# A change to a kernel

A Trainium2 kernel in raw Bass. Each change is traced through the code before it is run; then its result is given, and at the end why.

## The inputs

From the reference program:

~~~python
kernel_name = 'mk_flamingo_gated_d1_seqx_r8_4a3276'
~~~

The reference program's inputs, by name, type and shape:

~~~text
x: float32 [8, 128, 256]
ctx_2048: float32 [8, 128, 256]
g_xattn: float32 [1]
g_ffn: float32 [1]
L0_xattn_wq: float32 [256, 256]
L0_xattn_bq: float32 [256]
L0_xattn_wkv: float32 [512, 256]
L0_xattn_bkv: float32 [512]
L0_xattn_wp: float32 [256, 256]
L0_xattn_bp: float32 [256]
L0_ffn_gate_weight: float32 [64, 256]
L0_ffn_Wg: float32 [64, 176, 256]
L0_ffn_Wu: float32 [64, 176, 256]
L0_ffn_Wd: float32 [64, 256, 176]
L0_ffn_Sg: float32 [352, 256]
L0_ffn_Su: float32 [352, 256]
L0_ffn_Sd: float32 [256, 352]
~~~

## The kernel

This version passes the check below. Parts that the changes do not touch are left out, as marked.

~~~python
import concourse.bass as bass
from concourse import mybir
from contextlib import ExitStack
import numpy as np
P = 128
TILES, TOK, D = 8, 128, 256
T = TILES * TOK
HALF = T // 2
KC = D // P
HEADS, DH = 16, 16
VW = 32
ROWG = 4
HPC = HEADS // KC
EXPERTS, GROUPS, TOPG, TOPK = 64, 8, 3, 6
GSIZE = EXPERTS // GROUPS
CAP = 96
M = 176
MR = M - P
WG = 2 * M
ODD_AT = 64
MAINW = KC * WG + D
# ... lines 22 to 30 stand in the diff
NORM2 = ((0, 4), (4, 7), (7, 8))
H_BANK = (0, 1, 4, 5)
V_BANK = (4, 6, 7, 4)
UNIT_BUF = 4
ST_BANK = 2
Y_BANK = (7,) * (TILES - 2) + (5, 5)
RING = 8
# ... lines 38 to 46 stand in the diff
MARK, CHOSEN = 1.0, 2.0
SCALE = 1.0 / float(np.sqrt(DH))
def gated_block(nc, a, out):
    f32, bf16, u32 = mybir.dt.float32, mybir.dt.bfloat16, mybir.dt.uint32
    ALU, ACT, AX = mybir.AluOpType, mybir.ActivationFunctionType, mybir.AxisListType
    ctx = ExitStack()
    with ctx:
        def sb(name, shape, dt=f32):
            return ctx.enter_context(nc.sbuf_tensor(name, shape, dt))
        def sem(name):
            return ctx.enter_context(nc.semaphore(name))
# ... lines 58 to 64 stand in the diff
                at[0] += n
                return arena[0:parts, at[0] - n:at[0]]
            return cut
        stream = sb("stream", [P, 20 * T])
        cut = carver(stream)
        cut(20 * T - 10 * T)
        kEO = cut(KC * TILES * 2 * TOK).rearrange("p (c b j t) -> p c b j t", c=KC, b=TILES, j=2)
        qT = cut(KC * T).rearrange("p (c t) -> p c t", c=KC)
        probs = [cut(HEADS * TOK) for _ in range(2)]
        cut = carver(stream)
        wmain, wrem = [], []
        for _ in range(2):
            wmain += [cut(MAINW) for _ in range(RING)]
# ... lines 78 to 84 stand in the diff
        w_rows, w_fix = [cut(4 * D).rearrange("p (c h) -> p c h", c=4) for _ in range(2)]
        wkv = cut(KC * 2 * D).rearrange("p (k h) -> p k h", k=KC)
        vpad = cut(TILES * HEADS * VW).rearrange("p (b h e) -> p b h e", b=TILES, h=HEADS)
        headsT = [cut(4 * TOK) for _ in range(2)]
        cut = carver(scratch)
        sact = cut(3 * T)
        sgate = [cut(512) for _ in range(2)]
        key, key2 = [cut(HALF) for _ in range(2)]
        lists = cut(2 * EXPERTS, CAP)
        first, once = [cut(CAP, CAP) for _ in range(2)]
        slots = cut(EXPERTS, CAP)
        cut(T - 3 * EXPERTS - 2 * CAP)
        overT = cut(T, EXPERTS)
        logit, pexp, over = [cut(TILES * EXPERTS).rearrange("p (b e) -> p b e", b=TILES) for _ in range(3)]
        eout = cut(TILES * (EXPERTS + 8 - TOPK)).rearrange("p (b e) -> p b e", b=TILES)
        sup = [cut(512) for _ in range(2)]
        cut = carver(scratch)
        orow = [cut(D, CAP) for _ in range(OBUF)]
        gxT = [cut(KC * CAP).rearrange("p (k t) -> p k t", k=KC) for _ in range(2)]
# ... lines 104 to 116 stand in the diff
        wqT = sb("wqT", [P, KC, D])
        wpT = sb("wpT", [P, KC, D], bf16)
# ... lines 119 to 124 left out
        negmaxT = [sb(f"negmaxT{i}", [P, TOK], bf16) for i in range(2)]
        pick = sb("pick", [P, HEADS], bf16)
        kbias = sb("kbias", [P, KC, 2])
        rden = sb("rden", [P, 2, HEADS])
        ident = sb("ident", [P, P])
# ... lines 130 to 139 stand in the diff
        mv = sb("mv", [P, TILES, 2])
        veps = sb("veps", [P, TILES])
# ... lines 142 to 166 left out
        gout = sb("gout", [P, TILES, GROUPS + 8 - TOPG])
        gcap = sb("gcap", [P, TILES, GROUPS])
# ... lines 169 to 178 stand in the diff
        sgu = sb("sgu", [P, KC, 2, MS])
        sdn = sb("sdn", [P, 3, D])
        gw = [sb(f"gw{i}", [CAP, 1]) for i in range(4)]
        psum = ctx.enter_context(nc.psum_tensor("psum", [P, 8, 512], f32))
        bank = [psum[:, i] for i in range(8)]
        got_x, got_x2, got_w, got_w2, got_ctx, got_ctx2, got_kv, got_small, got_const, got_gate, got_tokv, got_shared, got_reverse = [
            sem(n) for n in ("got_x", "got_x2", "got_w", "got_w2", "got_ctx", "got_ctx2", "got_kv", "got_small", "got_const", "got_gate",
                             "got_tokv", "got_shared", "got_reverse")]
        got_main = [sem(f"got_main{r}") for r in range(2 * RING)]
# ... lines 188 to 198 stand in the diff
            sem(n) for n in ("mv_done", "bn_done", "bn2_done", "veps_done", "rstd_done", "nmr_done", "xn_done")]
        xq_done, xqT_psum, xqT_done = sem("xq_done"), sem("xqT_psum"), sem("xqT_done")
        w_done, w_psum, wT_done = sem("w_done"), sem("w_psum"), sem("wT_done")
        unit_psum, unit_done, odd_done, kbias_done = [sem(n) for n in ("unit_psum", "unit_done", "odd_done", "kbias_done")]
        v_psum, v_done = sem("v_psum"), sem("v_done")
        vpad_zero, headsT_done, heads_psum = sem("vpad_zero"), sem("headsT_done"), sem("heads_psum")
        s_psum, max_done, split_done, nm_psum, nm_done, st_psum, exp_done, pv_psum, norm_done, oq_done, att_chain, ors_done, round_done = [
            sem(n) for n in ("s_psum", "max_done", "split_done", "nm_psum", "nm_done", "st_psum", "exp_done",
                             "pv_psum", "norm_done", "oq_done", "att_chain", "ors_done", "round_done")]
        oT_psum, oT_done, y_psum, y1_done, x2_done = [
            sem(n) for n in ("oT_psum", "oT_done", "y_psum", "y1_done", "x2_done")]
        h_done, hT_psum, hT_done, logit_psum, shift_done, pexp_done = [
            sem(n) for n in ("h_done", "hT_psum", "hT_done", "logit_psum", "shift_done", "pexp_done")]
# ... lines 212 to 218 stand in the diff
        sg_psum, sgate_done, sact_done, sd_psum, base_done = [
            sem(n) for n in ("sg_psum", "sgate_done", "sact_done", "sd_psum", "base_done")]
# ... lines 221 to 229 stand in the diff
        def rem_slot(j):
            return j if j < PAIRS else PAIRS + j % PAIRS
        units = [("k", 0, 0), ("k", 1, 0), ("q", 0, 0), ("q", 1, 0), ("k", 0, 1), ("k", 1, 1), ("q", 0, 1), ("q", 1, 1)]
        token_rows = lambda t, n: t.rearrange("(a p) h -> p a h", p=P)[:, n]
        block = ctx.enter_context(nc.Block())
        @block.sync
        def _(sp):
            sp.dma_start(x[:, 0:4], a["x"][:, 0:4]).then_inc(got_x, 16)
            sp.dma_start(x[:, 4:8], a["x"][:, 4:8]).then_inc(got_x2, 16)
            sp.dma_start(w_rows[:, 0:2], a["w_rows"][:, 0:2]).then_inc(got_w, 16)
            sp.dma_start(wkv[:, :, 0:D], a["wkv"][:, :, 0:D]).then_inc(got_kv, 16)
            sp.dma_start(ctxT[:, :, 0:512], a["ctxT"][:, :, 0:512]).then_inc(got_ctx, 16)
            sp.dma_start(ctxT[:, :, 512:T], a["ctxT"][:, :, 512:T]).then_inc(got_ctx2, 16)
            sp.dma_start(w_rows[:, 2:4], a["w_rows"][:, 2:4]).then_inc(got_w2, 16)
            sp.dma_start(wkv[:, :, D:2 * D], a["wkv"][:, :, D:2 * D]).then_inc(got_w2, 16)
            sp.dma_start(gateT[:], a["gateT"]).then_inc(got_gate, 16)
            sp.dma_start(reverse[:], a["reverse"]).then_inc(got_reverse, 16)
            sp.wait_ge(pool_set, 1)
            sp.dma_start(table[T:ROWS].rearrange("(p a) h -> p (a h)", p=P), zeros[:]).then_inc(table_out, 16)
            sp.dma_start(sgu[:], a["sgu"]).then_inc(got_shared, 16)
            sp.dma_start(sdn[:, 0:2], a["sdn"][0:2 * P].rearrange("(c p) h -> p c h", p=P)).then_inc(got_shared, 16)
            sp.dma_start(sdn[0:SCH[2][1], 2], a["sdn"][2 * P:MS]).then_inc(got_shared, 16)
            def load(e, r):
                sp.dma_start(wmain[r], a["wmain"][e]).then_inc(got_main[r], 16)
            def load_rem(j, r):
                sp.dma_start(wrem[r], a["wrem"][j]).then_inc(got_rem[r], 16)
            for e in range(RING):
# ... lines 257 to 262 stand in the diff
            for e in range(RING, 2 * RING):
                load(e, e)
                if e % 2:
                    load_rem(e // 2, e // 2)
            for b in range(0, TILES, 2):
                sp.wait_ge(wrow_done, 1 + b // 4)
                for n in (b, b + 1):
                    sp.dma_start(table[P * n:P * n + P], rows[:, n]).then_inc(table_out, 16)
            with sp.Fori(0, LAPS) as lap:
                for r in range(RING):
                    if r % 2 == 0:
                        sp.wait_ge(down_psum, lap * PAIRS + (PAIRS + r // 2 + 1))
                        sp.nop(nofuse=True)
                    e = bass.ds(lap * RING + (2 * RING + r), 1)
                    load_from = a["wmain"][e].squeeze(0)
                    sp.dma_start(wmain[RING + r], load_from).then_inc(got_main[RING + r], 16)
# ... lines 279 to 295 stand in the diff
            g.memset(zeros[:], 0.0).then_inc(pool_set, 1)
            g.memset(vpad, 0.0).then_inc(vpad_zero, 1)
            pool.wait_ge(vpad_zero, 1)
            g.memset(vpad[:, :, :, DH:DH + 1], 1.0).then_inc(vpad_zero, 1)
            g.memset(neghalf[:], -0.5).then_inc(pool_set, 1)
            g.memset(onesb[:], 1.0).then_inc(pool_set, 1)
            g.memset(onesf[:], 1.0).then_inc(pool_set, 1)
            for i in range(2):
                g.memset(negmaxT[i][:], 0.0).then_inc(pool_set, 1)
            g.memset(gbest[:], MARK).then_inc(pool_set, 1)
            g.memset(gtop[:], MARK).then_inc(pool_set, 1)
            g.memset(cand[:], MARK).then_inc(pool_set, 1)
            g.memset(etop[:], MARK).then_inc(pool_set, 1)
            pool.wait_ge(veps_done, 1)
            pool.wait_ge(pool_set, 2)
            g.tensor_tensor(rstd[:], veps[:], neghalf[:], ALU.pow).then_inc(rstd_done, 1)
# ... lines 312 to 317 stand in the diff
                g.tensor_tensor(x[:, b], x[:, b], bvp[:, 1], ALU.add).then_inc(xp_done, 1)
            def residual(m):
                pool.wait_ge(y1_done, m + 1)
                g.tensor_tensor(x[:, m], xq[:, m], x[:, m], ALU.add).then_inc(x2_done, 1)
            def heads_to_int(b):
                pool.wait_ge(ors_done, b + 1)
                g.tensor_scalar(xn[:, b], xq[:, b], ors[:, b:b + 1], ROUND, ALU.mult, ALU.add).then_inc(round_done, 1)
                pool.wait_ge(round_done, b + 1)
                g.tensor_scalar(oq[:, b], xn[:, b], ROUND, None, ALU.subtract).then_inc(oq_done, 1)
            def norm2_rstd(i):
                n = slice(*NORM2[i])
# ... lines 329 to 331 left out
            for b in range(1, TILES):
                if b >= 3:
                    residual(b - 3)
# ... lines 335 to 347 stand in the diff
            residual(TILES - 1)
            norm2_rstd(2)
            def shared_hidden(u):
# ... lines 351 to 354 left out
                g.tensor_tensor(sact[0:n, c * T + 512 * h:c * T + 512 * h + 512], sgate[u % 2][0:n], sup[u % 2][0:n], ALU.mult).then_inc(sact_done, 1)
            for u in range(3):
                shared_hidden(u)
            for i, t in enumerate((first, once)):
# ... lines 359 to 384 stand in the diff
                    pool.wait_ge(gw_done, e + 1)
                    gather(e + GBUF)
# ... lines 387 to 389 left out
        def _(act):
            s = nc.scalar
            act.dma_start(bqk[:], a["bqk"]).then_inc(got_small, 16)
            act.dma_start(gates[:], a["gates"].broadcast_to([P, 2])).then_inc(got_small, 16)
            for i, t in enumerate((ident, before)):
                act.dma_start(t[:], a["consts"][:, P * i:P * i + P]).then_inc(got_const, 16)
            act.dma_start(slotc[:], a["consts"][:, 2 * P:]).then_inc(got_const, 16)
            for i in range(2):
                act.dma_start(bvp[:, i], a["bvp"][i:i + 1].broadcast_to([P, D])).then_inc(got_small, 16)
            def unit_out(u):
# ... lines 400 to 403 left out
                else:
                    s.activation(kEO[:, c, 4 * half:4 * half + 4, 0], bank[u % UNIT_BUF].rearrange("p (b t) -> p b t", b=4), ACT.Identity,
                                 bias=kbias[:, c, 0:1], scale=parity[:, 0:1]).then_inc(unit_done, 1)
            def normalise(b):
                s.activation(xn[:, b], x[:, b], ACT.Identity, bias=nmr[:, b:b + 1], scale=rstd[:, b:b + 1]).then_inc(xn_done, 1)
            def xq_across(j):
                act.wait_ge(xqT_psum, j + 1)
                s.activation(xqT[:, :, 256 * j:256 * j + 256], bank[6 + j % 2][:].rearrange("p (k t) -> p k t", k=KC), ACT.Copy).then_inc(xqT_done, 1)
# ... lines 412 to 422 left out
            s.activation(wqT[:].rearrange("p k (c o) -> p c k o", c=2), bank[4].rearrange("p (c k o) -> p c k o", c=2, k=KC), ACT.Copy).then_inc(wT_done, 1)
# ... lines 424 to 433 left out
            s.activation(wpT[:].rearrange("p k (c o) -> p c k o", c=2), bank[5][:, 0:256].bitcast(bf16).rearrange("p (c k o) -> p c k o", c=2, k=KC), ACT.Copy).then_inc(wT_done, 1)
            def negmax_across(b):
# ... lines 436 to 438 left out
                s.activation(negmaxT[b % 2][:], bank[7][:, 256:256 + TOK // 2].bitcast(bf16), ACT.Copy).then_inc(nm_done, 1)
            def heads_out(b):
# ... lines 441 to 443 left out
                s.activation(headsT[b % 2], bank[6], ACT.Copy).then_inc(headsT_done, 1)
            def heads_row(m):
                act.wait_ge(oT_psum, m + 1)
                s.activation(oT[m % 2][:], bank[6][:, 0:TOK].bitcast(bf16).rearrange("p (k t) -> p k t", k=KC), ACT.Copy).then_inc(oT_done, 1)
            def second_norm(b):
                s.activation(rows[:, b, 0:D], x[:, b], ACT.Identity, bias=nmr[:, b:b + 1], scale=rstd[:, b:b + 1]).then_inc(h_done, 1)
            def h_across(j):
                act.wait_ge(hT_psum, j + 1)
                s.activation(hT[:, :, 256 * j:256 * j + 256], bank[H_BANK[j]][:].rearrange("p (k t) -> p k t", k=KC), ACT.Copy).then_inc(hT_done, 1)
            def silu_gate(u):
                act.wait_ge(sg_psum, u + 1)
                if u >= 2:
                    act.wait_ge(sact_done, u - 1)
                n = SCH[u % 3][1]
                s.activation(sgate[u % 2][0:n], bank[2 * (u % 2)][0:n], ACT.Silu).then_inc(sgate_done, 1)
                s.activation(sup[u % 2][0:n], bank[2 * (u % 2) + 1][0:n], ACT.Copy).then_inc(sup_done, 1)
# ... lines 460 to 466 left out
            act.wait_ge(pool_set, 6)
# ... lines 468 to 498 left out
            h_across(3)
            exponentials(1)
# ... lines 501 to 508 stand in the diff
            for j in range(2):
                act.wait_ge(overT_psum, j + 1)
                s.activation(overT[:, 512 * j:512 * j + 512], bank[7][0:EXPERTS], ACT.Copy).then_inc(overT_done, 1)
# ... lines 512 to 515 left out
            def remainder(e, r):
                rows_at = ODD_AT * (r % 2)
                act.wait_ge(hidT_psum, e + 1)
# ... lines 519 to 527 stand in the diff
                if q:
                    remainder(j * 2 - 1, 2 * q - 1)
                silu_of(j * 2 + 1, 2 * q + 1)
                remainder(j * 2, 2 * q)
                if q:
                    rows_out(j - 1, q - 1, free)
# ... lines 534 to 540 left out
        def _(dve):
            v = nc.vector
            chain = [0]
            def link(ins):
                chain[0] += 1
                ins.then_inc(dve_chain, 1)
                dve.wait_ge(dve_chain, chain[0])
            def odd_out(u):
                what, c, half = units[u]
                dve.wait_ge(unit_done, u + 1)
                v.tensor_scalar(kEO[:, c, 4 * half:4 * half + 4, 1], bank[u % UNIT_BUF].rearrange("p (b t) -> p b t", b=4),
                                parity[:, 1:2], kbias[:, c, 1:2], ALU.mult, ALU.add).then_inc(odd_done, 1)
            def stats(b, done):
                v.bn_stats(stat[:, b], x[:, b]).then_inc(done, 1)
            def norm_scalars(done, base, meanwhile=lambda: None):
# ... lines 556 to 558 left out
                link(i)
                v.tensor_scalar(veps[:], mv[:, :, 1], EPS, None, ALU.add).then_inc(veps_done, 1)
                meanwhile()
                dve.wait_ge(rstd_done, base)
                v.scalar_tensor_tensor(out=nmr[:], in0=mv[:, :, 0], scalar=-1.0, in1=rstd[:], op0=ALU.mult, op1=ALU.mult).then_inc(nmr_done, 1)
            def fix_weights(i):
                link(v.tensor_reduce(wamax[:, i:i + 2], w_rows[:, i:i + 2], AX.X, ALU.max, apply_absolute_value=True))
                link(v.tensor_scalar(wsc[:, i:i + 2], wamax[:, i:i + 2], 1.0 / 127.0, 1e-8, ALU.mult, ALU.max))
                link(v.reciprocal(wrs[:, i:i + 2], wsc[:, i:i + 2]))
                for j in (i, i + 1):
                    last = v.tensor_scalar(w_fix[:, j], w_rows[:, j], wrs[:, j:j + 1], ROUND, ALU.mult, ALU.add)
                link(last)
            def wq_fixed():
                dve.wait_ge(got_w, 16)
                fix_weights(0)
                for i in range(2):
                    v.tensor_scalar(w_rows[:, i], w_fix[:, i], ROUND, wsc[:, i:i + 1], ALU.subtract, ALU.mult).then_inc(w_done, 1)
# ... lines 576 to 584 left out
            def quantise(half):
                for b in range(4 * half, 4 * half + 4):
                    i = v.tensor_scalar(xn[:, b], xn[:, b], qrs[:, b:b + 1], ROUND, ALU.mult, ALU.add)
                    if b % 2:
                        link(i)
                        for n in (b - 1, b):
                            v.tensor_scalar(xq[:, n], xn[:, n], ROUND, qsc[:, n:n + 1], ALU.subtract, ALU.mult).then_inc(xq_done, 1)
# ... lines 592 to 598 left out
            def values_of(j):
                dve.wait_ge(v_psum, j + 1)
                for b in (2 * j, 2 * j + 1):
                    v.tensor_tensor(vpad[:, b, :, 0:DH], bank[V_BANK[j]][:, D * (b % 2):D * (b % 2) + D].rearrange("p (h d) -> p h d", h=HEADS),
                                    bvp[:, 0].rearrange("p (h d) -> p h d", h=HEADS), ALU.add).then_inc(v_done, 1)
            dve.wait_ge(got_small, 64)
            dve.wait_ge(got_const, 48)
            v.tensor_tensor(kbias[:], bqk[:, 2:4].unsqueeze(2).broadcast_to([P, KC, 2]), parity.unsqueeze(1).broadcast_to([P, KC, 2]), ALU.mult).then_inc(kbias_done, 1)
            v.tensor_reduce(pick[:], ident[:].rearrange("p (i h) -> p h i", h=HEADS), AX.X, ALU.max).then_inc(consts_b, 1)
# ... lines 608 to 615 left out
            v.tensor_scalar(bvp[:, 1], bvp[:, 1], tg[:, 0:1], None, ALU.mult).then_inc(tbp_done, 1)
# ... lines 617 to 621 left out
            for i in range(2):
                v.tensor_scalar(wp_int[:, i], w_fix[:, 2 + i], ROUND, None, ALU.subtract).then_inc(w_done, 1)
                v.tensor_scalar(wdiag[:, i], ident[:], wsc[:, 2 + i:3 + i], None, ALU.mult).then_inc(w_done, 1)
# ... lines 625 to 627 left out
            def maximum(b, i):
                dve.wait_ge(s_psum, b + 1)
                v.tensor_reduce(rowmax[:, b % 2, HPC * i:HPC * (i + 1)].rearrange("p (r n) -> p r n", r=2),
                                psum[:, 2 * i:2 * i + 2].rearrange("p r (n m) -> p r n m", m=TOK), AX.X, ALU.max).then_inc(max_done, 1)
            def split_max(b):
# ... lines 633 to 635 left out
                v.tensor_scalar(negmax[:, u, :, 0:HEADS], four_times, -1.0, None, ALU.mult).then_inc(split_done, 1)
                dve.wait_ge(split_done, 2 * b + 1)
                v.scalar_tensor_tensor(out=negmax[:, u, :, HEADS:2 * HEADS], in0=four_times, scalar=-1.0, in1=negmax[:, u, :, 0:HEADS],
                                       op0=ALU.mult, op1=ALU.subtract).then_inc(split_done, 1)
# ... lines 640 to 642 left out
            def heads_normalised(b, u):
# ... lines 644 to 646 left out
                v.tensor_tensor(xq_flat[:, bass.ds(b * D, D)].rearrange("p (h d) -> p h d", h=HEADS), heads_out[:, :, 0:DH],
                                rden[:, u].unsqueeze(2).broadcast_to([P, HEADS, DH]), ALU.mult).then_inc(norm_done, 1)
            def heads_scale(b):
                one = bass.ds(b, 1)
                dve.wait_ge(norm_done, b + 1)
                v.tensor_reduce(oamax[:, one], xq_flat[:, bass.ds(b * D, D)], AX.X, ALU.max, apply_absolute_value=True).then_inc(att_chain, 1)
                dve.wait_ge(att_chain, STEPS * b + 2)
                v.tensor_scalar(osc[:, one], oamax[:, one], 1.0 / 127.0, 1e-8, ALU.mult, ALU.max).then_inc(att_chain, 1)
# ... lines 655 to 660 left out
            def project(m):
                dve.wait_ge(y_psum, m + 1)
                v.scalar_tensor_tensor(out=xq_flat[:, bass.ds(m * D, D)], in0=bank[Y_BANK[m]][:, 0:D], scalar=osc[:, bass.ds(m, 1)],
                                       in1=wscale[:], op0=ALU.mult, op1=ALU.mult).then_inc(y1_done, 1)
            def stats2(m):
                dve.wait_ge(x2_done, m + 1)
                v.bn_stats(stat_flat[:, bass.ds(m * 6, 6)], x_flat[:, bass.ds(m * D, D)]).then_inc(bn2_done, 1)
            def norm2_veps(i):
# ... lines 669 to 673 left out
                v.tensor_scalar(veps[:, n], mv[:, n, 1], EPS, None, ALU.add).then_inc(veps_done, 1)
            def norm2_nmr(i):
                n = slice(*NORM2[i])
                dve.wait_ge(rstd_done, 2 + i)
                v.scalar_tensor_tensor(out=nmr[:, n], in0=mv[:, n, 0], scalar=-1.0, in1=rstd[:, n], op0=ALU.mult, op1=ALU.mult).then_inc(nmr_done, 1)
# ... lines 679 to 703 left out
            def best_experts(half):
# ... lines 705 to 712 left out
                v.tensor_scalar(sel[:, n], eout[:, n, 0:EXPERTS], CHOSEN, None, ALU.is_equal).then_inc(sel_done, 1)
            def weights(half):
# ... lines 715 to 719 left out
                v.scalar_tensor_tensor(out=rows[:, n, D:ROW], in0=eout[:, n, 0:EXPERTS], scalar=CHOSEN, in1=pexp[:, n],
                                       op0=ALU.is_equal, op1=ALU.mult).then_inc(wrow_done, 1)
# ... lines 722 to 745 left out
            v.tensor_scalar(wscale[:], bank[5][:, 256:512], tg[:, 0:1], None, ALU.mult).then_inc(wT_done, 1)
# ... lines 747 to 756 left out
            v.tensor_scalar(xn[:, b], xq[:, b], ors[:, b:b + 1], ROUND, ALU.mult, ALU.add).then_inc(round_done, 1)
            dve.wait_ge(round_done, b + 1)
            v.tensor_scalar(oq[:, b], xn[:, b], ROUND, None, ALU.subtract).then_inc(oq_done, 1)
            dve.wait_ge(pool_set, 10)
# ... lines 761 to 775 left out
            best_groups(1)
            candidates(1)
# ... lines 778 to 786 stand in the diff
                if 8 * r + 8 < CAP:
                    link(v.match_replace(key, order[:, 8 * r:8 * r + 8], key, 0.0))
            def add_shared(j):
                dve.wait_ge(sd_psum, SD_ORDER.index(j) + 1)
                for b in (2 * j, 2 * j + 1):
                    v.scalar_tensor_tensor(out=x[:, b], in0=bank[SD_BANK[j]][:, D * (b % 2):D * (b % 2) + D], scalar=tg[:, 1:2],
                                           in1=x[:, b], op0=ALU.mult, op1=ALU.add).then_inc(base_done, 1)
# ... lines 794 to 796 left out
            v.scalar_tensor_tensor(out=over, in0=pos_bank, scalar=CAP - 1.0, in1=rows[:, :, D:ROW], op0=ALU.is_ge, op1=ALU.mult).then_inc(over_done, 1)
            for r in range(1, CAP // 8):
                round_(r)
# ... lines 800 to 806 stand in the diff
            v.tensor_copy(lists, bank[7][0:CAP, 0:2 * EXPERTS]).then_inc(lists_done, 1)
            dve.wait_ge(slot_psum, 1)
            choice, other = [bank[7][0:CAP, 256 + EXPERTS * i:256 + EXPERTS * (i + 1)] for i in range(2)]
# ... lines 810 to 820 stand in the diff
                dve.wait_ge(gT_psum, e + 1)
                v.tensor_copy(gxT[r % 2], bank[r % 2][:, 0:KC * CAP].rearrange("p (k t) -> p k t", k=KC)).then_inc(gxT_done, 1)
            def token_weights(e, r):
                v.tensor_scalar(gw[r % 4][:], gx[r % GBUF][:, bass.ds(e + D, 1)], slotc[0:CAP, 0:1], slotc[0:CAP, 1:2], ALU.mult, ALU.add).then_inc(gw_done, 1)
            def hidden(e, r):
                dve.wait_ge(silu_done, e + 1)
                dve.wait_ge(gw_done, e + 1)
                v.scalar_tensor_tensor(out=hid[r % 2], in0=silu[r % 2], scalar=gw[r % 4][:], in1=bank[2 + r % 2][0:CAP, M:2 * M],
                                       op0=ALU.mult, op1=ALU.mult).then_inc(hid_done, 1)
# ... lines 830 to 851 left out
            for j in range(FIRST):
                pair(j, j, True)
# ... lines 854 to 871 stand in the diff
            def unit(u):
                what, c, h = units[u]
# ... lines 874 to 887 left out
            def xq_across(j):
# ... lines 889 to 891 left out
                for k in range(KC):
                    for b in (2 * j, 2 * j + 1):
                        last = t.transpose(bank[6 + j % 2][:, 256 * k + P * (b % 2):256 * k + P * (b % 2) + P], xq[:, b, P * k:P * k + P], ident[:])
# ... lines 895 to 901 left out
            for c in range(2):
                for k in range(KC):
                    last = t.transpose(bank[4][:, 256 * c + P * k:256 * c + P * k + P], w_rows[:, c, P * k:P * k + P], ident[:])
# ... lines 905 to 979 left out
            def negmax_across(b):
# ... lines 981 to 983 left out
                t.transpose(bank[7][:, 256:256 + TOK // 2].bitcast(bf16), negmax[:, b % 2].rearrange("p r h -> p (r h)"), identb[:]).then_inc(nm_psum, 1)
# ... lines 985 to 1014 left out
            pe.wait_ge(pool_set, 4)
# ... lines 1016 to 1021 left out
            def h_across(j):
                pe.wait_ge(h_done, 2 * j + 2)
                for k in range(KC):
                    for b in (2 * j, 2 * j + 1):
                        last = t.transpose(bank[H_BANK[j]][:, 256 * k + P * (b % 2):256 * k + P * (b % 2) + P], rows[:, b, P * k:P * k + P], ident[:])
# ... lines 1027 to 1063 left out
            pe.wait_ge(y1_done, TILES)
            logits(2)
            h_across(3)
# ... lines 1067 to 1072 stand in the diff
                half = b // 4
                last = t.transpose(selT[EXPERTS * half:EXPERTS * (half + 1), P * (b % 4):P * (b % 4) + P], sel[:, b], identb[:])
            last.then_inc(selT_psum, 1)
            for b in range(TILES):
                dst = bank[6][:, EXPERTS * b:EXPERTS * b + EXPERTS]
                for c in range(b):
# ... lines 1079 to 1084 stand in the diff
                        last = t.matmul(bank[SD_BANK[j]][:, D * (b % 2):D * (b % 2) + D], sact[0:n, c * T + P * b:c * T + P * b + P], sdn[0:n, c], start=(c == 0), stop=(c == 2))
                last.then_inc(sd_psum, 1)
            shared_up(2, (1,))
            shared_up(3)
            shared_up(4)
            pe.wait_ge(over_done, 1)
# ... lines 1091 to 1104 stand in the diff
            t.transpose(bank[7][0:CAP, 0:2 * EXPERTS], order[:], ident[:]).then_inc(lists_psum, 1)
            pe.wait_ge(lists_done, 1)
# ... lines 1107 to 1109 left out
            for i, (w, src, w_last, src_last) in enumerate(((first, of_first, once, of_second), (reverse[:], of_second, once, of_first))):
# ... lines 1111 to 1114 left out
            pe.wait_ge(sact_done, 6)
            shared_down(3)
            shared_down(2)
            def rows_across(e, r, times):
                pe.wait_ge(got_rows[r % GBUF], times * 16 + 16 * (r // GBUF + 1))
                for k in range(KC):
                    last = t.transpose(bank[r % 2][:, CAP * k:CAP * k + CAP], gx[r % GBUF][:, P * k:P * k + P], ident[0:CAP, 0:CAP])
                last.then_inc(gT_psum, 1)
            def up(e, r, times):
                slot = main_slot(r)
                pe.wait_ge(got_main[slot], 16 if r < RING else times * 16 + 16 * (r // RING))
                pe.wait_ge(gxT_done, e + 1)
                for k in range(KC):
                    last = t.matmul(bank[2 + r % 2][0:CAP, 0:WG], gxT[r % 2][:, k], wgu[slot][:, k], start=(k == 0), stop=(k == KC - 1))
                last.then_inc(up_psum, 1)
            def hidden_across(e, r):
                rows_at = ODD_AT * (r % 2)
                pe.wait_ge(hid_done, e + 1)
                if r:
                    pe.wait_ge(hidT_done, e)
                    pe.wait_ge(hidR_done, e)
                t.transpose(bank[6][:, 0:CAP], hid[r % 2][:, 0:P], ident[0:CAP, 0:CAP])
                t.transpose(bank[7][0:rows_at + MR, CAP * (r % 2):CAP * (r % 2) + CAP], hid[r % 2][:, P - rows_at:M], ident[0:CAP, 0:CAP]).then_inc(hidT_psum, 1)
            def down(j, q, times):
                slot = rem_slot(q)
                pe.wait_ge(got_rem[slot], 16 if q < PAIRS else times * 16 + 16 * (q // PAIRS))
                pe.wait_ge(hidT_done, j * 2 + 2)
                pe.wait_ge(hidR_done, j * 2 + 2)
                if q:
                    pe.wait_ge(orow_done, j * 2)
                for i in range(2):
                    t.matmul(bank[4 + i][0:CAP, 0:D], hidT[(2 * q + i) % 4], wdn[main_slot(2 * q + i)], start=True, stop=False)
                for i in range(2):
                    rows_at = slice(ODD_AT * i, ODD_AT * i + MR)
                    last = t.matmul(bank[4 + i][0:CAP, 0:D], hidR[q % 2][rows_at], wrem[slot][rows_at], start=False, stop=True)
# ... lines 1150 to 1164 left out
            pe.wait_ge(base_done, TILES)
            for j in range(FIRST):
                pair(j, j, 0, True)
            for j in range(FIRST, EXPERTS // 2):
# ... lines 1169 to 1188 stand in the diff
def kernel(**inputs):
    import concourse.bacc as _bacc
    from concourse.bass_utils import run_bass_kernel_spmd as _run
    g = {k: np.asarray(v) for k, v in inputs.items()}
    n = lambda k: g["L0_" + k]
    lay = np.ascontiguousarray
    consts, tokv, reverse = constants()
    chunks = lambda t: lay(t.reshape(KC, P, -1).transpose(1, 0, 2))
    wg, wu = n("ffn_Wg"), n("ffn_Wu")
    wdn = n("ffn_Wd").transpose(0, 2, 1)
    wgu = np.concatenate([wg, wu], 1).reshape(EXPERTS, WG, KC, P).transpose(0, 3, 2, 1).reshape(EXPERTS, P, KC * WG)
    wrem = np.zeros((EXPERTS // 2, ODD_AT + MR, D), wdn.dtype)
    wrem[:, 0:MR], wrem[:, ODD_AT:] = wdn[0::2, P:], wdn[1::2, P:]
    arrays = {
        "x": lay(g["x"].transpose(1, 0, 2)),
        "ctxT": chunks(g["ctx_2048"].reshape(T, D).T),
        "wkv": chunks(n("xattn_wkv").T),
        "w_rows": lay(np.concatenate([n("xattn_wq").reshape(2, P, D), n("xattn_wp").reshape(2, P, D)]).transpose(1, 0, 2)),
        "bqk": lay(np.concatenate([n("xattn_bq").reshape(2, P), n("xattn_bkv")[:D].reshape(2, P)]).T),
        "bvp": np.stack([n("xattn_bkv")[D:], n("xattn_bp")]),
        "gates": np.concatenate([g["g_xattn"], g["g_ffn"]])[None],
        "consts": consts,
        "tokv": tokv,
        "reverse": reverse,
        "gateT": chunks(n("ffn_gate_weight").T),
        "wmain": lay(np.concatenate([wgu, wdn[:, 0:P]], 2)),
        "wrem": wrem,
        "sgu": lay(np.stack([n("ffn_Sg"), n("ffn_Su")]).reshape(2, MS, KC, P).transpose(3, 2, 0, 1)),
        "sdn": lay(n("ffn_Sd").T),
# ... lines 1218 to 1220 left out
    out = nc.dram_tensor("out", (TILES, TOK, D), mybir.dt.float32, kind="ExternalOutput").ap()
# ... lines 1222 to 1224 left out
~~~

## The check

Each version is built for the chip and then run in the instruction-level simulator with its race detector on. The run must end, and the outputs must be finite and agree with the reference within bounds. A version can fail by a data race, a semaphore race, a deadlock, NaN or inf, wrong values, a read of memory that it has not written, or a refusal by the build. The simulator fills memory that was never written with NaN and refuses most reads of bytes that still belong to an earlier tile. The race detector takes semaphore waits and drains, with what follows from them, as order. Queue order serves between TensorE's matmuls and transposes, except in the row-tile case below; on another engine it does not order a compute instruction's write after an earlier compute instruction's read, whatever the distance. It also counts as data races, when nothing orders them, two engines on one PSUM bank and 32-partition quadrant, reads included; two matmuls from different row tiles of one tiling mode into one bank and quadrant; and two Pool instructions in which different Q7 cores both read or both write the same 16 partitions, the cores being counted from each operand's start partition. A wait on an engine's compute instruction covers its earlier compute instructions. Most reads of SBUF or PSUM bytes last written under another tensor's name are refused, padding included.

## Change 1, to the kernel above

~~~diff
--- before.py
+++ after.py
@@ -22,9 +22,11 @@
 MS = 352
 SCH = [(0, 128), (128, 128), (256, 96)]
 ROW = D + EXPERTS
-SPARE = T
-LASTROW = T + CAP
 ROWS = T + 2 * P
+RANK = 16
+SUMMED = 4
+LASTROW = TOPK * T + EXPERTS * CAP
+PARTS = LASTROW + EXPERTS
 LOGIT_BANK = (7, 6)
 SD_BANK = (4, 5, 6, 3)
 SD_ORDER = (1, 0, 3, 2)
@@ -38,9 +40,7 @@
 PAIRS = RING // 2
 GBUF = 8
 OBUF = 8
-ACCS = 3
 BEHIND = 3
-BASE = ACCS - 1
 EPS = 1e-5
 ROUND = 12582912.0
 LOWEST = -87.33
@@ -58,7 +58,7 @@
         def dram(name, shape, dt=f32):
             return nc.dram_tensor(name, shape, dt, kind="Internal").ap()
         table = dram("table", (ROWS, ROW))
-        acc = [dram(f"acc{i}", (ROWS, D)) for i in range(ACCS)]
+        parts = dram("parts", (PARTS, D))
         def carver(arena):
             at = [0]
             def cut(n, parts=P):
@@ -78,7 +78,8 @@
             wrem += [cut(D, ODD_AT + MR) for _ in range(PAIRS)]
         wgu = [w[:, 0:KC * WG].rearrange("p (k m) -> p k m", k=KC) for w in wmain]
         wdn = [w[:, KC * WG:] for w in wmain]
-        third_sum = cut(TILES * D).rearrange("p (b h) -> p b h", b=TILES)
+        cut = carver(stream)
+        ranked = [cut(TOPK * D) for _ in range(TILES)]
         scratch = sb("scratch", [P, 10880])
         cut = carver(scratch)
         xqT = cut(KC * T).rearrange("p (k t) -> p k t", k=KC)
@@ -104,13 +105,12 @@
         silu, hid = [[cut(M, CAP) for _ in range(2)] for _ in range(2)]
         hidT = [cut(CAP) for _ in range(4)]
         hidR = [cut(CAP, ODD_AT + MR) for _ in range(2)]
-        lastrow = cut((ACCS + 1) * D, EXPERTS).rearrange("p (i h) -> p i h", i=ACCS + 1)
+        lastrow = cut(D, EXPERTS)
         cut = carver(scratch[:, 7 * T:])
         gx = [cut(ROW, CAP) for _ in range(GBUF)]
         x = sb("x", [P, TILES, D])
         xn = sb("xn", [P, TILES, D])
         xq = sb("xq", [P, TILES, D])
-        sums = [xn, xq, third_sum]
         ctxT = sb("ctxT", [P, KC, T])
         hT = ctxT
         wp_int = sb("wp_int", [P, 2, D], bf16)
@@ -130,10 +130,12 @@
         identb = sb("identb", [P, P], bf16)
         before = sb("before", [P, P])
         beforeb = sb("beforeb", [P, P], bf16)
+        lowerb = sb("lowerb", [P, P], bf16)
         onesb = sb("onesb", [P, P], bf16)
         onesf = sb("onesf", [P, P])
-        slotc = sb("slotc", [P, 2 + EXPERTS + 2])
-        parity = slotc[:, 2 + EXPERTS:]
+        slotc = sb("slotc", [P, 2 + 2 * EXPERTS + 2])
+        rowbase, spare = slotc[:, 2:2 + EXPERTS], slotc[:, 2 + EXPERTS:2 + 2 * EXPERTS]
+        parity = slotc[:, 2 + 2 * EXPERTS:]
         tokv = xn[:, 0:4].rearrange("p b h -> p (b h)").rearrange("p (i t) -> p i t", i=2)
         zeros = sb("zeros", [P, 2 * ROW])
         stat = sb("stat", [P, TILES, 6])
@@ -169,10 +171,10 @@
         cand = sb("cand", [P, TILES, EXPERTS + 8 - TOPK])
         etop = sb("etop", [P, TILES, 8])
         sel = sb("sel", [P, TILES, EXPERTS], bf16)
+        selS = sb("selS", [P, HALF], bf16)
         last = sb("last", [P, 4])
         order = sb("order", [2 * EXPERTS, CAP])
         reverse = sb("reverse", [CAP, CAP])
-        slotv = sb("slotv", [CAP, 2, EXPERTS])
         empty = sb("empty", [CAP, EXPERTS])
         gidx = sb("gidx", [CAP, EXPERTS], u32)
         sidx = sb("sidx", [CAP, EXPERTS], u32)
@@ -188,11 +190,12 @@
         got_rem = [sem(f"got_rem{r}") for r in range(2 * PAIRS)]
         got_rows = [sem(f"got_rows{i}") for i in range(GBUF)]
         table_out = sem("table_out")
-        acc_in = [sem(f"acc_in{i}") for i in range(ACCS)]
+        parts_zero = sem("parts_zero")
+        out_done = [sem(f"out_done{i}") for i in range(OBUF)]
         got_last = sem("got_last")
-        got_acc = [sem(f"got_acc{i}") for i in range(4)]
+        got_ranked = [sem(f"got_ranked{b}") for b in range(TILES)]
         stored = sem("stored")
-        pool_set, dve_chain, act_chain, pool_chain = sem("pool_set"), sem("dve_chain"), sem("act_chain"), sem("pool_chain")
+        pool_set, dve_chain = sem("pool_set"), sem("dve_chain")
         tanh_done, tbp_done, xp_done = sem("tanh_done"), sem("tbp_done"), sem("xp_done")
         consts_b = sem("consts_b")
         mv_done, bn_done, bn2_done, veps_done, rstd_done, nmr_done, xn_done = [
@@ -212,7 +215,7 @@
         wrow_done, sel_done, selT_psum, key_done, pos_psum, over_done, overT_psum, overT_done = [
             sem(n) for n in ("wrow_done", "sel_done", "selT_psum", "key_done", "pos_psum", "over_done",
                              "overT_psum", "overT_done")]
-        selS_done, key_made = sem("selS_done"), sem("key_made")
+        selS_done, rank_psum, key_made = sem("selS_done"), sem("rank_psum"), sem("key_made")
         slotc_done, lists_done, lists_psum = sem("slotc_done"), sem("lists_done"), sem("lists_psum")
         order_done, slot_psum, idx_done = sem("order_done"), sem("slot_psum"), sem("idx_done")
         sup_done = sem("sup_done")
@@ -221,9 +224,8 @@
         gT_psum, gxT_done, up_psum, silu_done, hid_done, hidT_psum, hidT_done, down_psum, gw_done, orow_done, sidx_done = [
             sem(n) for n in ("gT_psum", "gxT_done", "up_psum", "silu_done", "hid_done", "hidT_psum", "hidT_done", "down_psum",
                              "gw_done", "orow_done", "sidx_done")]
-        hidR_done, landed = sem("hidR_done"), sem("landed")
-        last_done, corr_psum, sum_done, y_done = [sem(n) for n in ("last_done", "corr_psum", "sum_done", "y_done")]
-        FILL = 2 * 16
+        hidR_done = sem("hidR_done")
+        corr_psum, sum_done, y_done = [sem(n) for n in ("corr_psum", "sum_done", "y_done")]
         FIRST, LAPS = PAIRS + 1, EXPERTS // RING - 2
         def main_slot(e):
             return e if e < RING else RING + e % RING
@@ -257,6 +259,8 @@
                 load(e, e)
                 if e % 2:
                     load_rem(e // 2, e // 2)
+            sp.dma_start(parts[0:TOPK * T].rearrange("(p a b) h -> p a (b h)", p=P, b=2),
+                         zeros[:, 0:2 * D].unsqueeze(1).broadcast_to([P, TOPK * T // P // 2, 2 * D])).then_inc(parts_zero, 16)
             sp.wait_ge(oq_done, TILES)
             sp.dma_start(tokv, a["tokv"]).then_inc(got_tokv, 16)
             sp.wait_ge(pv_psum, TILES)
@@ -279,17 +283,15 @@
                     if r % 2:
                         j = bass.ds(lap * PAIRS + (2 * PAIRS + r // 2), 1)
                         sp.dma_start(wrem[PAIRS + r // 2], a["wrem"][j].squeeze(0)).then_inc(got_rem[PAIRS + r // 2], 16)
-            for i in range(ACCS):
-                sp.wait_ge(acc_in[i], FILL + 16 * len(range(i, EXPERTS, ACCS)))
-            for i in range(ACCS):
-                sp.dma_start(lastrow[:, i], acc[i][LASTROW:LASTROW + EXPERTS]).then_inc(got_last, 16)
-            for j in range(4):
-                for i, t in enumerate(sums):
-                    sp.dma_start(t[:, 2 * j:2 * j + 2], token_rows(acc[i][0:T], slice(2 * j, 2 * j + 2))).then_inc(got_acc[j], 16)
-            for j in range(4):
-                sp.wait_ge(y_done, j + 1)
-                sp.dma_start(out[2 * j:2 * j + 2].rearrange("b p h -> p b h"), xn[:, 2 * j:2 * j + 2]).then_inc(stored, 16)
-            sp.wait_ge(stored, 64)
+            for i in range(OBUF):
+                sp.wait_ge(out_done[i], 16 * (EXPERTS // OBUF))
+            sp.dma_start(lastrow, parts[LASTROW:LASTROW + EXPERTS]).then_inc(got_last, 16)
+            for b in range(TILES):
+                sp.dma_start(ranked[b], parts[TOPK * TOK * b:TOPK * TOK * (b + 1)].rearrange("(p k) h -> p (k h)", k=TOPK)).then_inc(got_ranked[b], 16)
+            for b in range(TILES):
+                sp.wait_ge(y_done, b + 1)
+                sp.dma_start(out[b], xn[:, b]).then_inc(stored, 16)
+            sp.wait_ge(stored, 16 * TILES)
         @block.gpsimd
         def _(pool):
             g = nc.gpsimd
@@ -312,6 +314,9 @@
             pool.wait_ge(got_const, 48)
             g.tensor_copy(identb[:], ident[:]).then_inc(consts_b, 1)
             g.tensor_copy(beforeb[:], before[:]).then_inc(consts_b, 1)
+            g.tensor_copy(lowerb[:], before[:]).then_inc(pool_set, 1)
+            pool.wait_ge(pool_set, 11)
+            g.memset(lowerb[0:EXPERTS, EXPERTS:P], 0.0).then_inc(pool_set, 1)
             pool.wait_ge(tbp_done, 1)
             for b in range(TILES):
                 pool.wait_ge(xn_done, b + 1)
@@ -335,13 +340,6 @@
                 if b == TILES - 1:
                     norm2_rstd(0)
                 heads_to_int(b - 1)
-            pool.wait_ge(pool_set, 1)
-            for i in range(ACCS):
-                if i != BASE:
-                    g.dma_start(acc[i][0:T].rearrange("(p a) h -> p a h", p=P),
-                                zeros[:, 0:D].unsqueeze(1).broadcast_to([P, TILES, D])).then_inc(acc_in[i], 16)
-            for i in range(ACCS):
-                g.dma_start(acc[i][T:ROWS].rearrange("(p a) h -> p (a h)", p=P), zeros[:, 0:2 * D]).then_inc(acc_in[i], 16)
             residual(TILES - 3)
             residual(TILES - 2)
             norm2_rstd(1)
@@ -359,26 +357,20 @@
                 g.tensor_tensor(t, ident[0:CAP, 0:CAP], slotc[0:CAP, i:i + 1].broadcast_to([CAP, CAP]), ALU.mult).then_inc(slotc_done, 1)
             pool.wait_ge(got_tokv, 16)
             pool.wait_ge(selS_done, 1)
-            g.tensor_tensor(key2, key2, tokv[:, 1], ALU.mult).then_inc(key_done, 1)
+            g.tensor_tensor(key2, selS[:], tokv[:, 1], ALU.mult).then_inc(key_done, 1)
             for u in range(3, 6):
                 shared_hidden(u)
             def gather(e):
                 g.indirect_dma_start(gx[e % GBUF], None, table, bass.IndirectOffsetOnAxis(gidx[:, e:e + 1], 0)).then_inc(got_rows[e % GBUF], 16)
             def scatter(e):
                 pool.wait_ge(orow_done, e + 1)
-                pool.wait_ge(acc_in[e % ACCS], FILL + 16 * (e // ACCS))
-                if e >= ACCS:
-                    pool.sem_inc(landed, 1)
-                g.indirect_dma_start(acc[e % ACCS], bass.IndirectOffsetOnAxis(sidx[:, e:e + 1], 0), orow[e % OBUF], None,
-                                     compute_op=ALU.add).then_inc(acc_in[e % ACCS], 16)
+                g.indirect_dma_start(parts, bass.IndirectOffsetOnAxis(sidx[:, e:e + 1], 0), orow[e % OBUF], None).then_inc(out_done[e % OBUF], 16)
             pool.wait_ge(table_out, 16 * (TILES + 1))
             pool.wait_ge(idx_done, 1)
+            pool.wait_ge(sact_done, 6)
             for e in range(GBUF):
                 gather(e)
-                if e == 4:
-                    pool.wait_ge(base_done, TILES)
-                    pool.wait_ge(acc_in[BASE], 16)
-                    g.dma_start(token_rows(acc[BASE][0:T], slice(0, TILES)), x[:]).then_inc(acc_in[BASE], 16)
+            pool.wait_ge(parts_zero, 16)
             pool.wait_ge(sidx_done, 1)
             for e in range(EXPERTS + BEHIND):
                 if e + GBUF < EXPERTS:
@@ -501,8 +493,7 @@
             silu_gate(0)
             silu_gate(1)
             act.wait_ge(selT_psum, 1)
-            act.wait_ge(key_made, 1)
-            s.activation(key2, bank[4][:, 0:HALF // 2].bitcast(bf16), ACT.Copy).then_inc(selS_done, 1)
+            s.activation(selS[:], bank[4][:, 0:HALF // 2].bitcast(bf16), ACT.Copy).then_inc(selS_done, 1)
             silu_gate(2)
             silu_gate(3)
             silu_gate(4)
@@ -519,9 +510,9 @@
                 s.activation(hidR[r // 2 % 2][rows_at:rows_at + MR], bank[7][rows_at:rows_at + MR, CAP * (r % 2):CAP * (r % 2) + CAP], ACT.Copy).then_inc(hidR_done, 1)
             def rows_out(j, q, free):
                 act.wait_ge(down_psum, j + 1)
-                if free:
-                    act.wait_ge(landed, j * 2 + 2 - OBUF)
                 for i in range(2):
+                    if free:
+                        act.wait_ge(out_done[(2 * q + i) % OBUF], 16 * ((2 * q + i) // OBUF))
                     s.activation(orow[(2 * q + i) % OBUF], bank[4 + i][0:CAP, 0:D], ACT.Copy).then_inc(orow_done, 1)
             def pair(j, q, free):
                 silu_of(j * 2, 2 * q)
@@ -778,9 +769,9 @@
             best_experts(1)
             weights(1)
             pos_bank = bank[6][:].rearrange("p (b e) -> p b e", b=TILES)
-            dve.wait_ge(selT_psum, 1)
-            dve.wait_ge(got_tokv, 16)
-            v.tensor_tensor(key, bank[4][:, 0:HALF // 2].bitcast(bf16), tokv[:, 0], ALU.mult).then_inc(key_made, 1)
+            dve.wait_ge(rank_psum, 1)
+            dve.wait_ge(selS_done, 1)
+            v.tensor_tensor(key, bank[5], selS[:], ALU.mult).then_inc(key_made, 1)
             dve.wait_ge(key_made, 1)
             def round_(r):
                 link(v.max(order[:, 8 * r:8 * r + 8], key))
@@ -800,7 +791,7 @@
                 if r == 4:
                     dve.wait_ge(key_done, 1)
                     link(v.tensor_reduce(last[:, 0:1], key2, AX.X, ALU.max))
-                    link(v.tensor_scalar(last[:, 1:2], last[:, 0:1], -1.0, T + 1.0, ALU.mult, ALU.add))
+                    link(v.tensor_scalar(last[:, 1:2], last[:, 0:1], -float(RANK), RANK * (T + 1.0), ALU.mult, ALU.add))
                     link(v.scalar_tensor_tensor(out=last[:, 2:3], in0=last[:, 0:1], scalar=0.0, in1=last[:, 1:2], op0=ALU.is_gt, op1=ALU.mult))
             v.tensor_copy(order[:, CAP - 1:CAP], last[:, 2:3]).then_inc(order_done, 1)
             dve.wait_ge(lists_psum, 1)
@@ -810,11 +801,12 @@
             link(v.tensor_copy(slots, choice))
             link(v.scalar_tensor_tensor(out=empty[:], in0=slots, scalar=0.0, in1=other, op0=ALU.is_equal, op1=ALU.mult))
             link(v.tensor_tensor(slots, slots, empty[:], ALU.add))
-            v.tensor_scalar(gidx[:], slots, -1.0, float(T), ALU.mult, ALU.add).then_inc(idx_done, 1)
-            link(v.tensor_scalar(slotv[:, 1], slots, slotc[0:CAP, 0:1], None, ALU.mult))
-            link(v.scalar_tensor_tensor(out=empty[:], in0=slotv[:, 1], scalar=0.0, in1=slotc[0:CAP, 2:2 + EXPERTS], op0=ALU.is_equal, op1=ALU.mult))
-            link(v.tensor_scalar(slotv[:, 0], slotv[:, 1], -1.0, float(T), ALU.mult, ALU.add))
-            v.tensor_tensor(sidx[:], slotv[:, 0], empty[:], ALU.add).then_inc(sidx_done, 1)
+            v.tensor_scalar(gidx[:], slots, -1.0 / RANK, T + 0.4, ALU.mult, ALU.add).then_inc(idx_done, 1)
+            link(v.scalar_tensor_tensor(out=empty[:], in0=slots, scalar=0.0, in1=spare[0:CAP], op0=ALU.is_equal, op1=ALU.mult))
+            dve.wait_ge(idx_done, 1)
+            link(v.scalar_tensor_tensor(out=slots, in0=gidx[:], scalar=float(RANK + TOPK), in1=slots, op0=ALU.mult, op1=ALU.add))
+            link(v.scalar_tensor_tensor(out=slots, in0=slots, scalar=slotc[0:CAP, 0:1], in1=rowbase[0:CAP], op0=ALU.mult, op1=ALU.add))
+            v.tensor_tensor(sidx[:], slots, empty[:], ALU.add).then_inc(sidx_done, 1)
             for j in SD_ORDER[:3]:
                 add_shared(j)
             def rows_across(e, r):
@@ -854,18 +846,12 @@
             for j in range(FIRST, EXPERTS // 2):
                 pair(j, j, j + 1 < EXPERTS // 2)
             hidden_across(EXPERTS - 1, EXPERTS - 1)
-            dve.wait_ge(got_last, 16 * ACCS)
-            for i in range(1, ACCS):
-                v.tensor_tensor(lastrow[:, ACCS], lastrow[:, ACCS if i > 1 else 0], lastrow[:, i], ALU.add).then_inc(last_done, 1)
-                dve.wait_ge(last_done, i)
-            for j in range(4):
-                dve.wait_ge(got_acc[j], 16 * ACCS)
-                two = xn[:, 2 * j:2 * j + 2]
-                for i in range(1, ACCS):
-                    v.tensor_tensor(two, two, sums[i][:, 2 * j:2 * j + 2], ALU.add).then_inc(sum_done, 1)
-                    dve.wait_ge(sum_done, (ACCS - 1) * j + i)
-                dve.wait_ge(corr_psum, j + 1)
-                v.tensor_tensor(two, two, bank[j][:].rearrange("p (b h) -> p b h", b=2), ALU.add).then_inc(y_done, 1)
+            for b in range(TILES):
+                dve.wait_ge(got_ranked[b], 16)
+                v.tensor_reduce(xn[:, b], ranked[b][:, 0:SUMMED * D].rearrange("p (k h) -> p h k", k=SUMMED), AX.X, ALU.add).then_inc(sum_done, 1)
+                dve.wait_ge(sum_done, b + 1)
+                dve.wait_ge(corr_psum, b + 1)
+                v.tensor_tensor(xn[:, b], xn[:, b], bank[b][:, 0:D], ALU.add).then_inc(y_done, 1)
         @block.tensor
         def _(pe):
             t = nc.tensor
@@ -1067,6 +1053,8 @@
             logits(3)
             shared_up(1)
             shared_up(2, (0,))
+            pe.wait_ge(got_tokv, 16)
+            t.matmul(bank[5][:], ident[:], tokv[:, 0], start=True, stop=False)
             pe.wait_ge(sel_done, 2)
             selT = bank[4][:, 0:HALF // 2].bitcast(bf16)
             for b in range(TILES):
@@ -1079,6 +1067,9 @@
                     t.matmul(dst, onesb[:], sel[:, c], start=(c == 0), stop=False)
                 last = t.matmul(dst, beforeb[:], sel[:, b], start=(b == 0), stop=True)
             last.then_inc(pos_psum, 1)
+            pe.wait_ge(selS_done, 1)
+            pe.wait_ge(pool_set, 12)
+            t.matmul(bank[5][:], lowerb[:], selS[:], start=False, stop=True).then_inc(rank_psum, 1)
             def shared_down(j):
                 for b in (2 * j, 2 * j + 1):
                     for c, (m0, n) in enumerate(SCH):
@@ -1091,14 +1082,13 @@
             for j in range(2):
                 if j:
                     pe.wait_ge(sact_done, 3)
+                    pe.wait_ge(key_made, 1)
                     shared_down(1)
                     pe.wait_ge(overT_done, j)
                 for b in range(4):
                     last = t.transpose(bank[7][0:EXPERTS, P * b:P * b + P], over[:, 4 * j + b], ident[:])
                 last.then_inc(overT_psum, 1)
             shared_up(5)
-            pe.wait_ge(key_made, 1)
-            pe.wait_ge(selS_done, 1)
             shared_down(0)
             pe.wait_ge(order_done, 1)
             pe.wait_ge(overT_done, 2)
@@ -1169,20 +1159,27 @@
                 pair(j, j, 0, j + 1 < EXPERTS // 2)
             hidden_across(EXPERTS - 1, EXPERTS - 1)
             down(EXPERTS // 2 - 1, EXPERTS // 2 - 1, 0)
-            pe.wait_ge(last_done, ACCS - 1)
-            for j in range(4):
-                for b in (2 * j, 2 * j + 1):
-                    last = t.matmul(bank[j][:, D * (b % 2):D * (b % 2) + D], overT[:, P * b:P * b + P], lastrow[:, ACCS], start=True, stop=True)
+            pe.wait_ge(orow_done, EXPERTS)
+            pe.wait_ge(got_last, 16)
+            for b in range(TILES):
+                t.matmul(bank[b][:, 0:D], overT[:, P * b:P * b + P], lastrow, start=True, stop=False)
+                t.matmul(bank[b][:, 0:D], ident[:], x[:, b], start=False, stop=False)
+            for b in range(TILES):
+                pe.wait_ge(got_ranked[b], 16)
+                for k in range(SUMMED, TOPK):
+                    last = t.matmul(bank[b][:, 0:D], ident[:], ranked[b][:, D * k:D * k + D], start=False, stop=(k == TOPK - 1))
                 last.then_inc(corr_psum, 1)
 def constants():
     slot = np.arange(P)
     notlast = np.where(slot == CAP - 1, 0.0, 1.0)
-    spare = np.repeat(slot[:, None].astype(np.float64), EXPERTS, 1)
-    spare[CAP - 1] = CAP + np.arange(EXPERTS)
+    rowbase = np.full((P, EXPERTS), -float(RANK * T))
+    rowbase[CAP - 1] = LASTROW + np.arange(EXPERTS)
+    spare = slot[:, None] + CAP * np.arange(EXPERTS)[None] + 0.0
+    spare[CAP - 1:] = 0.0
     odd = (slot // DH % 2).astype(np.float64)
-    c = np.concatenate([np.eye(P), np.triu(np.ones((P, P)), 1), notlast[:, None], 1 - notlast[:, None], spare, 1 - odd[:, None], odd[:, None]], 1)
+    c = np.concatenate([np.eye(P), np.triu(np.ones((P, P)), 1), notlast[:, None], 1 - notlast[:, None], rowbase, spare, 1 - odd[:, None], odd[:, None]], 1)
     tok = np.arange(T).reshape(2, 1, HALF)
-    tokv = np.repeat(np.stack([T - tok, tok + 1], 2), EXPERTS, 1).reshape(P, 2, HALF)
+    tokv = np.repeat(np.stack([RANK * (T - tok), tok + 1], 2), EXPERTS, 1).reshape(P, 2, HALF)
     reverse = np.zeros((CAP, CAP))
     reverse[:CAP - 1, :CAP - 1] = np.eye(CAP - 1)[::-1]
     return c.astype(np.float32), tokv.astype(np.float32), reverse.astype(np.float32)
~~~

### Trace

**1. Inventory, in the diff's order.**
- Constants: `SPARE`, `ACCS`, `BASE` go; `RANK = 16`, `SUMMED = 4`, `LASTROW = 12288`, `PARTS = 12352` come.
- DRAM: three `acc` tensors become one `parts`.
- `third_sum` becomes eight `ranked` views of `stream`; `lastrow` shrinks to D columns.
- `lowerb` and `selS` are new, `slotc` is 64 columns wider, `slotv` goes.
- Semaphores: `parts_zero`, `out_done[8]`, `got_ranked[8]`, `rank_psum` come; `acc_in`, `got_acc`, `landed`, `last_done`, `act_chain`, `pool_chain` go.
- SP: zero fill of `parts`, new tail.
- Pool: builds `lowerb`; `key2` from `selS`; plain scatter; waits changed before the gathers.
- ACT: selection copied into `selS`; `rows_out` waits on `out_done`.
- DVE: `key` from bank 5; new index arithmetic; new tail.
- PE: two matmuls into bank 5, moved waits, new tail over banks 0-7.
- `constants()`: `rowbase`, `spare`, scaled `tokv`.

**2. `lowerb` and `pool_set`.** The memsets before it number ten: zeros, neghalf, onesb, onesf, two negmaxT, gbest, gtop, cand, etop. The copy makes 11, `pool.wait_ge(pool_set, 11)` orders the overlapping memset, and that makes 12, which PE awaits. Both Pool writes start at partition 0, so the cores agree. `before[p,q]` is 1 for p<q; clearing rows 0-63, columns 64-127 leaves one strict triangle per token half.

**3. Bank 5.** The first matmul is `start=True` over all 512 columns, with `tokv` [128,512]. Could anyone still read bank 5? Y tiles 6 and 7 end with `pe.wait_ge(y1_done, TILES)`. `h_across(3)` is copied out by ACT into the `hT` columns that `logits(3)` consumes; the body of `logits` is left out, and its wait for that copy is not printed. Between the two matmuls PE uses banks 0-3 (`shared_up`), 4 (`selT`) and 6 (`pos`), so no other `first_mm` touches bank 5; the Trainium skill's PSUM page says the second then adds, since the bits are set. The lhsT/rhs pairs are fp32/fp32 and bf16/bf16. DVE reads after `rank_psum`; `shared_down(1)`, the next writer of bank 5, waits `key_made`.

**4. Bank 4.** The waits removed before `shared_down(0)` guarded reads of `selT`. DVE no longer reads it, and ACT's copy is covered by the `selS_done` wait before the `lowerb` matmul, earlier in PE order. Nothing is lost.

**5. Does this order of waits form a cycle?** PE waits `selS_done`; ACT before it has only `silu_gate(0)` and `silu_gate(1)`, fed by earlier `shared_up` calls, and `selT_psum`, already issued. DVE waits `rank_psum` after producing `sel_done` 2. `got_tokv` needs `oq_done` 8, from attention, and the `parts` fill ahead of it on SP only needs `zeros`, awaited by `pool_set` 1. No cycle appears.

**6. `key`, `key2`.** `key = (16*(T-tok)+rank)*sel`, rank 0..5, at most 16384+5: exact in fp32. `key2` overlies older scratch data; Pool waits `selS_done`, ACT waited `selT_psum`, so PE's older reads are done. `last` gives 16*(T+1)-16*(tok+1) = 16*(T-tok), rank 0.

**7. `gidx`.** tok - rank/16 + 0.4 lies between tok+0.0875 and tok+0.4. Truncation or rounding both give tok. An empty slot gives 1024.4, so row 1024, a zero row of `table`.

**8. `sidx`.** `gidx*22 + slots` = 6*tok + rank + 16384. With `rowbase` -16384 it is 6*tok+rank, at most 6143. Empty: 22528-16384 = 6144, plus slot + 96e, at most 6144+94+6048 = 12286. Slot 95 becomes 0 + 12288+e, and its `spare` is 0. Indices are thus unique inside a scatter, which the DMA page demands, and also between scatters, as (tok, rank) names one expert. The in-place writes of `slots` follow `idx_done` and links, so earlier reads are ordered.

**9. Are all `ranked` bytes written?** The fill is 128x24x512 elements = 6144 rows, from `zeros[:, 0:512]` of 640 columns; Pool waits `parts_zero` before any scatter. All 64 last rows are written by slot 95. Over-capacity tokens stay zero and come through `overT`.

**10. Early gathers over scratch.** `gx` starts at 7168 and ends at 9728. `over` (8192-8704) was read by PE before `lists_psum`, hence before `idx_done`. `sup[0]` starts at 9232, under gathers 6 and 7; the new `pool.wait_ge(sact_done, 6)` covers Pool's reads. `sup[1]` starts at 9744, outside. The removed `base_done` wait served the copy of `x`, now gone.

**11. `orow` reuse.** Expert 0: wait 0. Expert 8: `out_done[0]` >= 16, scatter 0. Expert 63: `out_done[7]` >= 112, seven scatters. This rests on q = j, unrolled as PE and DVE print it; ACT's loop and its `free` values are left out. Scatter 0 is issued at Pool trip 3, after `gw_done` 4, so expert 8's output cannot be needed first. SP waits 8*16 = 128 each.

**12. Tail.** `ranked` covers `stream` 0..12288, over the weights. SP has all `out_done`, which follow `orow_done`, hence PE's last `down`. View [768 rows] -> [128, 1536] puts rank k at D*k. PE waits `orow_done` 64: ACT's reads of banks 4-7 are done. Banks 0-3: PE already waited `gxT_done` and `hid_done` for expert 63. Each bank holds one group: `overT`, `x`, ranks 4 and 5; `base_done` was awaited. DVE sums ranks 0-3 into `xn`, waits `corr_psum` b+1, and adds with one PSUM input. Old readers of `tokv` in `xn`: PE through `rank_psum`, Pool through `key_done`. Output stores total 128.

**13. Limits.** SBUF grows by 256+256+1024-512 = 1024 bytes; the whole total cannot be formed. Semaphores rise by 7. Hidden uses of removed names cannot be excluded.

**14. Weighing.** No fault was found. The riskiest new access is the set of unordered scatters into one `parts`; the `spare` and `rowbase` lines make their rows disjoint, provided that accesses are judged by actual rows. A pass is forecast.

Verdict before the run: it passes the check (chance of passing: 80 in 100).

### Result

The version passed the check. It also gave the right result on a Trainium2 chip.

## Why change 1 passed

A near version failed with a data race:

~~~text
RaceCondition: Single-core race (core 0)
WRITE(scratch) without proper synchronization with prior op READ(scratch) which is Pool instruction #63, but this WRITE is only synchronized with Pool instructions through #62. The current op is SDMA packets on SWDGE queue 0 (qPoolDynamic) engines 0,1,2,3,4,5,6,7,8,9,10,11,12,13,14,15 (#6 on engine 0).
Prior Instruction I-361 :  PL TensorTensor wait:S[sup_done]>=5 out=[dt.float32@scratch_set+1536:[[10880, 128], [1, 512]]] in=[dt.float32@scratch_set+3072:[[10880, 128], [1, 512]], dt.float32@scratch_set+9232:[[10880, 128], [1, 512]]] op=AluOpType.mult  update:S[sact_done]++1
[cut]
~~~

From that version to this one (the hunks that bear on the fault; 4 others are left out):

~~~diff
--- before.py
+++ after.py
@@ -367,4 +368,5 @@
             pool.wait_ge(table_out, 16 * (TILES + 1))
             pool.wait_ge(idx_done, 1)
+            pool.wait_ge(sact_done, 6)
             for e in range(GBUF):
                 gather(e)
~~~

The place most easily broken is `scratch` under the first gathers. By the carver, `gx` starts at 7·T = 7168 with 320 columns a slot, so `gx[6]` is 9088–9408 and `gx[7]` 9408–9728; both lie over `sup[0]`, 9232–9744. Pool reads `sup[0]` in `shared_hidden(4)`.

The message names that read: `scratch_set+9232`, `wait:S[sup_done]>=5`, output at 1536 = T + 512. The writer is SWDGE packets, likely gather 6, the first slot to reach 9232. They were ordered only through Pool instruction #62, the read being #63. Of the differing lines, `pool.wait_ge(sact_done, 6)` closes this: six increments mean every `shared_hidden` has completed before the first gather.

In the kernel before change 1, `pool.wait_ge(base_done, TILES)` at `e == 4` stood ahead of gathers 5 to 7, and `base_done` depends on `shared_down(3)`, which follows PE's `sact_done` 6 wait. Change 1 removes that wait, so the new one replaces its cover.

The deciding rule is the checker's: only semaphore waits and drains order a Pool read before a later write, not queue order. The GPSIMD page agrees that completion gates only what waits on the semaphore.

The trace in hindsight. The forecast was right. Step 10 decided it: it placed `sup[0]` under gathers 6 and 7 and closed it with the `sact_done` wait. It understated the removed `base_done` wait, which also covered those gathers.

Step 3, "Between the two matmuls PE uses banks 0-3 (`shared_up`)", is false: `shared_up(1)` and `shared_up(2, (0,))` precede the first bank 5 matmul, and the next `shared_up` call follows the second; only banks 4 and 6 are written between.

Step 5, "only `silu_gate(0)` and `silu_gate(1)`", is false: `h_across(3)` and `exponentials(1)` also come earlier on ACT.

Step 12, "ACT's reads of banks 4-7 are done", leaves a gap at bank 6: the printed `remainder` and `rows_out` on ACT read only banks 7, 4 and 5, and bank 6's copy into `hidT` is covered by PE's own `hidT_done` wait in `down`.

Step 14 ranked the scatters riskiest, not this access. Steps 3 and 11 flagged left-out lines; step 11's trip 3 also rests on the unprinted scatter call. The pass settles the doubt over scatters judged by row, in the simulator.

To carry over. When a change removes a wait placed among a run of gathers, list every buffer aliased under the later gathers' slots and check that another wait still covers its last readers, those on the gathers' own issuing engine included.
